# A change to a kernel

A Trainium2 kernel in raw Bass. Each change is traced through the code before it is run; then its result is given, and at the end why.

## The inputs

From the reference program:

~~~python
kernel_name = 'mk_perceiver_d4_seqx_r8_a4b21f'
~~~

The reference program's inputs, by name, type and shape:

~~~text
x: float32 [32, 64, 256]
ctx_1024: float32 [32, 128, 128]
mask_BxS2_bf1: bool [32, 128]
L0_xattn_Wq: float32 [256, 2048]
L0_xattn_Wk: float32 [128, 1024]
L0_xattn_Wv: float32 [128, 1024]
L0_xattn_Wo: float32 [2048, 256]
L0_attn_W_in: float32 [256, 256]
L0_attn_b_in: float32 [256]
L0_attn_W_gate: float32 [256, 256]
L0_attn_b_gate: float32 [256]
L0_attn_forget_lambda: float32 [256]
L0_ffn_wg: float32 [8, 256]
L0_ffn_gate_w: float32 [8, 256, 512]
L0_ffn_up_w: float32 [8, 256, 512]
L0_ffn_down_w: float32 [8, 512, 256]
L0_ffn_shared_gate_w: float32 [256, 512]
L0_ffn_shared_up_w: float32 [256, 512]
L0_ffn_shared_down_w: float32 [512, 256]
L1_xattn_Wq: float32 [256, 256]
L1_xattn_bq: float32 [256]
L1_xattn_Wk: float32 [128, 256]
L1_xattn_bk: float32 [256]
L1_xattn_Wv: float32 [128, 256]
L1_xattn_bv: float32 [256]
L1_xattn_Wkv_dca: float32 [128, 512]
L1_xattn_bkv_dca: float32 [512]
L1_xattn_qn_w: float32 [16]
L1_xattn_qn_b: float32 [16]
L1_xattn_kn_w: float32 [16]
L1_xattn_kn_b: float32 [16]
L1_xattn_kn_dca_w: float32 [16]
L1_xattn_kn_dca_b: float32 [16]
L1_xattn_Wo: float32 [256, 256]
L1_xattn_bo: float32 [256]
L1_attn_Wq: float32 [256, 256]
L1_attn_bq: float32 [256]
L1_attn_Wk: float32 [64, 256]
L1_attn_bk: float32 [64]
L1_attn_Wv: float32 [64, 256]
L1_attn_bv: float32 [64]
L1_attn_Wo: float32 [256, 256]
L1_attn_bo: float32 [256]
L1_ffn_W_r: float32 [8, 256]
L1_ffn_b_r: float32 [8]
L1_ffn_W1: float32 [1024, 256]
L1_ffn_b1: float32 [1024]
L1_ffn_W2: float32 [256, 1024]
L1_ffn_b2: float32 [256]
L1_ffn_A1: float32 [8, 8, 256]
L1_ffn_B1: float32 [8, 1024, 8]
L1_ffn_A2: float32 [8, 8, 1024]
L1_ffn_B2: float32 [8, 256, 8]
L2_xattn_Wq: float32 [256, 256]
L2_xattn_bq: float32 [256]
L2_xattn_Wk: float32 [128, 256]
L2_xattn_bk: float32 [256]
L2_xattn_Wv: float32 [128, 256]
L2_xattn_bv: float32 [256]
L2_xattn_Wkv_dca: float32 [128, 512]
L2_xattn_bkv_dca: float32 [512]
L2_xattn_qn_w: float32 [16]
L2_xattn_qn_b: float32 [16]
L2_xattn_kn_w: float32 [16]
L2_xattn_kn_b: float32 [16]
L2_xattn_kn_dca_w: float32 [16]
L2_xattn_kn_dca_b: float32 [16]
L2_xattn_Wo: float32 [256, 256]
L2_xattn_bo: float32 [256]
L2_attn_ln_w: float32 [256]
L2_attn_ln_b: float32 [256]
L2_attn_Wk: float32 [256, 256]
L2_attn_Wv: float32 [256, 256]
L2_attn_Wr: float32 [256, 256]
L2_attn_Wo: float32 [256, 256]
L2_attn_mix_k: float32 [256]
L2_attn_mix_v: float32 [256]
L2_attn_mix_r: float32 [256]
L2_attn_time_decay: float32 [256]
L2_attn_current_token_weight: float32 [256]
L2_ffn_w_gating: float32 [2, 256, 1024]
L2_ffn_w_linear: float32 [1024, 256]
L3_xattn_Wq: float32 [256, 256]
L3_xattn_bq: float32 [256]
L3_xattn_Wk: float32 [128, 256]
L3_xattn_bk: float32 [256]
L3_xattn_Wv: float32 [128, 256]
L3_xattn_bv: float32 [256]
L3_xattn_Wkv_dca: float32 [128, 512]
L3_xattn_bkv_dca: float32 [512]
L3_xattn_qn_w: float32 [16]
L3_xattn_qn_b: float32 [16]
L3_xattn_kn_w: float32 [16]
L3_xattn_kn_b: float32 [16]
L3_xattn_kn_dca_w: float32 [16]
L3_xattn_kn_dca_b: float32 [16]
L3_xattn_Wo: float32 [256, 256]
L3_xattn_bo: float32 [256]
L3_attn_W_in: float32 [1024, 256]
L3_attn_conv_w: float32 [512, 4]
L3_attn_conv_b: float32 [512]
L3_attn_W_x: float32 [160, 512]
L3_attn_W_dt: float32 [512, 128]
L3_attn_b_dt: float32 [512]
L3_attn_A_log: float32 [512, 16]
L3_attn_Dp: float32 [512]
L3_attn_W_out: float32 [256, 512]
L3_ffn_W1: float32 [7, 256, 256]
L3_ffn_Wg: float32 [7, 256, 256]
L3_ffn_W2: float32 [7, 256, 256]
L3_ffn_Ws1: float32 [256, 256]
L3_ffn_Wsg: float32 [256, 256]
L3_ffn_Ws2: float32 [256, 256]
L3_ffn_gate_w: float32 [256, 7]
L3_ffn_gate_b: float32 [7]
L3_ffn_biases: float32 [7]
~~~

## The kernel

This version passes the check below. Parts that the changes do not touch are left out, as marked.

~~~python
from contextlib import ExitStack
import numpy as np
import concourse.bass as bass
from concourse import mybir
ALU = mybir.AluOpType
ACT = mybir.ActivationFunctionType
AX = mybir.AxisListType.X
F32 = mybir.dt.float32
BF16 = mybir.dt.bfloat16
U8 = mybir.dt.uint8
I32 = mybir.dt.int32
ts = bass.ts
P = 128
B, S, D = 32, 64, 256
# ... lines 15 to 21 left out
NT = T // P
# ... lines 23 to 31 left out
def bcast(ap, axis, n):
    v = ap.unsqueeze(axis)
    shape = list(v.shape)
    shape[axis] = n
    return v.broadcast_to(shape)
def semaphores(nc, ctx, prefix, names):
    made = {n: nc.alloc_semaphore(prefix + n) for n in names.split()}
    ctx.callback(lambda: (nc.clear_and_free_semaphores(list(made.values())), nc.all_engine_barrier()))
    return made
def sb(k, ctx, name, shape, dt=F32):
    return ctx.enter_context(k.nc.sbuf_tensor(k.prefix + name, shape, dt))
# ... lines 43 to 47 left out
def layer_norm(k, src, dst, prefetch=None):
# ... lines 49 to 51 left out
    k.prefix = f"ln{k.stage}_"
    with ExitStack() as ctx:
        sem = semaphores(nc, ctx, k.prefix, "mean centred square var log rstd normed")
# ... lines 55 to 112 left out
    def __init__(self, k, ctx, sem, src, dst, banks=1, name="ln", own=None):
        self.k, self.src, self.dst, self.banks, self.ring = k, src, dst, banks, dst.shape[2] // CH
        self.sem = {f"ln_{n}": sem[f"{name}_{n}"] for n in self.STEPS.split()}
# ... lines 116 to 156 left out
class Logits:
    SEMS = " raw raw_copied logits"
    def __init__(self, k, ctx, sem, ln, w_r, slots, p_l):
        self.k, self.sem, self.ln, self.w_r, self.slots, self.p_l = k, sem, ln, w_r, slots, p_l
        self.flat = sb(k, ctx, "raw_logits", [P, 2, P])
    def products(self, pe, c):
# ... lines 163 to 170 left out
        mm.then_inc(self.sem["raw"], 1)
    def copied(self, act, c):
        act.wait_ge(self.sem["raw"], c + 1)
        if c >= 2:
            act.wait_ge(self.sem["logits"], c - 1)
        act.copy(self.flat[:, c % 2, :], self.slots[c % len(self.slots)]).then_inc(self.sem["raw_copied"], 1)
    def turned(self, pe, c):
        pe.wait_ge(self.sem["raw_copied"], c + 1)
        pe.transpose(self.p_l[:, ts(c, P)], self.flat[:, c % 2, :], self.k.ident[:, :]).then_inc(self.sem["logits"], 1)
def gated_scan(k):
    nc = k.nc
    RING = 3
    with ExitStack() as ctx:
        k.prefix = "gs_"
        sem = semaphores(nc, ctx, "gs_", "ln1 ln2 lam proj gates sig alpha asq fix logged beta drive gated scanned added" + Norm.SEMS)
# ... lines 186 to 275 left out
        def _(v):
# ... lines 277 to 279 left out
            def square(c):
# ... lines 281 to 283 left out
                v.memset(flat(alpha, c)[:, 0:H2 * CH:S], 0.0).then_inc(sem["fix"], 1)
# ... lines 285 to 315 left out
def cross_attention_wide(k):
    nc = k.nc
    NH, NG = 16, 8
    scale = float(1.0 / np.sqrt(128.0))
    with ExitStack() as ctx:
        k.prefix = "xw_"
# ... lines 322 to 348 left out
        k.prefix = "xp_"
        with ExitStack() as pre:
            sem = semaphores(nc, pre, "xp_", "merged copied")
# ... lines 352 to 358 left out
                        pe.wait_ge(sem["copied"], n - 3)
# ... lines 360 to 374 left out
                                       ACT.Copy, scale=scale).then_inc(sem["copied"], 1)
                    else:
                        act.activation(vo_h[:, 2 * n - 16:2 * n - 14, :].rearrange("p h f -> p (h f)"), p_m[:, n % 4, :],
                                       ACT.Copy).then_inc(sem["copied"], 1)
# ... lines 379 to 383 left out
        k.prefix = "xw_"
        sem = semaphores(nc, ctx, "xw_", "q_proj q_copied scored masked_scores maxed shifted exped summed recip normed turned "
# ... lines 386 to 388 left out
        prob = sb(k, ctx, "prob", [P, 2, NG, S2])
        probT = sb(k, ctx, "probT", [P, 2, NG, S2])
        ctxm = sb(k, ctx, "ctx_masked", [P, 2, 4, DC])
        nmax = sb(k, ctx, "nmax", [P, NG])
# ... lines 393 to 395 left out
        p_s = ps(k, ctx, "p_s", [P, NG, S2])
# ... lines 397 to 406 left out
        def _(pe):
# ... lines 408 to 418 left out
            def project_out(i):
                pe.wait_ge(sem["mixed_read"], 4 * i + 4)
# ... lines 421 to 425 left out
            def score(i, b, first=False):
                n = 2 * i + b
                for half in range(2):
# ... lines 429 to 433 left out
                    mm.then_inc(sem["scored"], 1)
            def mix(i, b, first=False):
                n = 2 * i + b
                pe.wait_ge(sem["masked"], n + 1)
                if not first:
                    pe.wait_ge(sem["mixed_read"], 2 * n)
                pe.wait_ge(sem["turned"], 2 * n + 2)
# ... lines 441 to 445 left out
                mm.then_inc(sem["mixed"], 1)
# ... lines 447 to 464 left out
        def _(act):
            act.preload_act_table(ACT.Exp)
            def copy_q(i, q):
                act.wait_ge(sem["q_proj"], 4 * i + q + 1)
                act.copy(qs[:, 2 * q:2 * q + 2, :, :].rearrange("p g b t -> p (g b t)"), p_q[:, q % 2, :]).then_inc(sem["q_copied"], 1)
            def exponentials(i, b):
                for half in range(2):
                    part = prob[:, b, 4 * half:4 * half + 4, :]
                    act.wait_ge(sem["shifted"], 4 * i + 2 * b + half + 1)
                    act.activation(part, part, ACT.Exp).then_inc(sem["exped"], 1)
            def mixed(i, b):
                act.wait_ge(sem["mixed"], 2 * i + b + 1)
                for h in range(2):
                    act.copy(us[:, h:NH:2, ts(b, S)].rearrange("p g (a t) -> p g a t", a=2),
                             p_u[:, 2 * h:2 * h + 2, 0:NG * QU].rearrange("p a (g t) -> p g a t", t=QU)).then_inc(sem["mixed_read"], 1)
# ... lines 480 to 495 left out
        def _(v):
# ... lines 497 to 500 left out
            def mask_scores(i, b, half):
                n, part = 2 * i + b, slice(4 * half, 4 * half + 4)
                v.wait_ge(sem["scored"], 2 * n + half + 1)
                v.tensor_tensor(prob[:, b, part, :], p_s[:, part, :], bcast(bias[:, ts(n, S2)], 1, 4), ALU.add).then_inc(sem["masked_scores"], 1)
            def shift(i, b, half):
                n, part = 2 * i + b, slice(4 * half, 4 * half + 4)
                v.wait_ge(sem["masked_scores"], 2 * n + half + 1)
                v.tensor_reduce(nmax[:, part], prob[:, b, part, :], AX, ALU.max, negate=True).then_inc(sem["maxed"], 1)
                v.wait_ge(sem["maxed"], 2 * n + half + 1)
                v.tensor_tensor(prob[:, b, part, :], prob[:, b, part, :], bcast(nmax[:, part], 2, S2), ALU.add).then_inc(sem["shifted"], 1)
            def sums(i, b):
                n = 2 * i + b
                for half in range(2):
                    part = slice(4 * half, 4 * half + 4)
                    v.wait_ge(sem["exped"], 2 * n + half + 1)
                    v.tensor_reduce(rsum[:, 0, part], prob[:, b, part, :], AX, ALU.add).then_inc(sem["summed"], 1)
                    v.wait_ge(sem["summed"], 2 * n + half + 1)
                    v.reciprocal(rsum[:, 1, part], rsum[:, 0, part]).then_inc(sem["recip"], 1)
            def turn(i, b, first=False):
                n = 2 * i + b
                for half in range(2):
                    part = slice(4 * half, 4 * half + 4)
                    v.wait_ge(sem["normed"], 2 * n + half + 1)
                    if not first:
                        v.wait_ge(sem["mixed"], n - 1)
                    v.transpose(probT[:, b, part, :].rearrange("p g s -> p (g s)"), prob[:, b, part, :].rearrange("p g s -> p (g s)")).then_inc(sem["turned"], 1)
# ... lines 527 to 551 left out
        def _(g):
            def mask_context(n):
                g.wait_ge(s_x[n % ROUND], 16 * (n // ROUND + 1))
                if n >= 2:
                    g.wait_ge(sem["mixed"], n - 1)
                g.tensor_tensor(ctxm[:, n % 2, :, :], ctxr[:, n % ROUND, :, :], bcast(maskf[:, n, :], 2, DC), ALU.mult).then_inc(sem["masked"], 1)
            mask_context(0)
            for n in range(B):
                for half in range(2):
                    part = slice(4 * half, 4 * half + 4)
                    g.wait_ge(sem["recip"], 2 * n + half + 1)
                    g.tensor_tensor(prob[:, n % 2, part, :], prob[:, n % 2, part, :], bcast(rsum[:, 1, part], 2, S2), ALU.mult).then_inc(sem["normed"], 1)
# ... lines 564 to 579 left out
def sparse_experts(k, layer, E, I, top, biases):
# ... lines 581 to 587 left out
    with ExitStack() as ctx:
        k.prefix = f"{layer}f_"
# ... lines 590 to 594 left out
        before = sb(k, ctx, "before", [P, P])
# ... lines 596 to 624 left out
        def shared_gate_up(pe, sem, p_g, p_u, c, m, first=0):
# ... lines 626 to 632 left out
        def shared_down(pe, sem, p_d, c, first=0):
# ... lines 634 to 649 left out
        def shared_add(v, sem, p_d, c, first=0):
            v.wait_ge(sem["down"], c - first + 1)
            v.tensor_tensor(k.x[:, :, ts(c, CH)], k.x[:, :, ts(c, CH)], p_d[:, :, :], ALU.add).then_inc(sem["added"], 1)
        k.prefix = f"{layer}r_"
        with ExitStack() as pre:
            sem = semaphores(nc, pre, k.prefix, "shifted exped step picked counted based numbered sorted listed lists turned copied reset gated upped silued hidden down added" + Norm.SEMS + Logits.SEMS)
# ... lines 656 to 703 left out
                    sp.wait_ge(sem["copied"], n + 1)
# ... lines 705 to 708 left out
            def _(pe):
# ... lines 710 to 726 left out
                for n in range(NT // 2):
                    if n >= 2:
                        pe.wait_ge(sem["copied"], n - 1)
# ... lines 730 to 732 left out
                    mm.then_inc(sem["turned"], 1)
# ... lines 734 to 749 left out
                        pe.wait_ge(sem["copied"], NT // 2)
# ... lines 751 to 761 left out
            def _(act):
# ... lines 763 to 775 left out
                act.wait_ge(sem["shifted"], 1)
                act.activation(pr[:, :, :], lg[:, :, :], ACT.Exp).then_inc(sem["exped"], 1)
                for n in range(NT // 2):
                    act.wait_ge(sem["turned"], n + 1)
                    act.copy(rows[:, 2 * n:2 * n + 2, :].rearrange("p t d -> p (t d)"), p_d[:, n % 2, :]).then_inc(sem["copied"], 1)
# ... lines 781 to 797 left out
            def _(v):
# ... lines 799 to 803 left out
                def soften():
# ... lines 805 to 810 left out
                    v.tensor_tensor(lg[:, :, :], logits, bcast(small[:, :], 2, E), ALU.add).then_inc(sem["shifted"], 1)
                    v.wait_ge(sem["exped"], 1)
# ... lines 813 to 941 left out
        k.prefix = f"{layer}b_"
# ... lines 943 to 946 left out
        with ExitStack() as mid:
            sem = semaphores(nc, mid, k.prefix, "turned_x x_copied gated upped silued hidden turned_h h_copied down y_copied "
# ... lines 949 to 1035 left out
            def _(act):
                act.preload_act_table(ACT.Silu)
                for b in range(NB + 1):
# ... lines 1039 to 1043 left out
                    if b >= 1:
                        act.wait_ge(sem["turned_h"], b)
                        act.copy(hT[:, (b - 1) % 2, :, :], p_h).then_inc(sem["h_copied"], 1)
# ... lines 1047 to 1072 left out
        k.prefix = f"{layer}c_"
        sem = semaphores(nc, ctx, k.prefix, "scaled combined folded")
# ... lines 1075 to 1115 left out
class PackedNorm:
# ... lines 1117 to 1121 left out
        self.sem = {n: sem[f"pn_{n}"] for n in self.STEPS.split()}
# ... lines 1123 to 1131 left out
    def copied(self, act):
        act.wait_ge(self.sem["mean"], 1)
        act.copy(self.stat[:, 0, :], self.p_stat).then_inc(self.sem["copied"], 1)
    def spread(self, pe, pair):
        pe.wait_ge(self.s_c, 16)
        pe.wait_ge(self.sem["copied"], 1)
# ... lines 1138 to 1152 left out
        pe.wait_ge(self.sem["copied"], 1)
# ... lines 1154 to 1176 left out
def cross_attention_narrow(k, layer):
# ... lines 1178 to 1183 left out
    HALF = 2 * S2
    with ExitStack() as ctx:
        k.prefix = f"{layer}x_"
        sem = semaphores(nc, ctx, k.prefix, "projected_half merged_keys merged merged_bias merged_out copied projected biased squared tallied logged inverse widened scaled ready out_bias "
                                            "zeroed valued v_main v_copied q_spread scored maxed shifted exped summed recip normed "
                                            "turned turned_read mixed mixed_read out_proj added biased_x" + PackedNorm.SEMS)
# ... lines 1190 to 1212 left out
        qx = sb(k, ctx, "qx", [P, 4, H2, 2, S])
        vx = sb(k, ctx, "vx", [P, 2, H2, 8, 2 * HD])
        prob = sb(k, ctx, "prob", [P, 4, 4, H2, S2])
        probT = sb(k, ctx, "probT", [P, H2, 4, 2, S])
        us = sb(k, ctx, "u", [P, 2, H2, P])
        nmax = sb(k, ctx, "nmax", [P, 2, 2, 4, H2])
        rsum = sb(k, ctx, "rsum", [P, 2, 4, 2, 4, H2])
        shifts = [k.vec(L + n) for n in ("qn_b", "kn_b", "kn_dca_b")]
        p_sf = ps(k, ctx, "p_s", [P, 4, CH])
        p_s = p_sf[:, :, 0:HALF].rearrange("p r (o s) -> p r o s", o=H2)
# ... lines 1223 to 1266 left out
        def _(pe):
# ... lines 1268 to 1288 left out
            def turned_before(n):
                if n >= 3:
                    pe.wait_ge(sem["turned_read"], 2 * (n - 2))
# ... lines 1292 to 1296 left out
                    pe.wait_ge(sem["copied"], 1)
                elif i == 1:
                    pe.wait_ge(sem["copied"], 3)
# ... lines 1300 to 1322 left out
                pe.wait_ge(sem["copied"], 4 if i >= 1 else 2)
# ... lines 1324 to 1337 left out
            def score(n):
                pe.wait_ge(sem["q_spread"], n + 1)
                if n % 4 == 0:
                    pe.wait_ge(sem["ready"], unit_of(KN, n // 4) + 1)
                if n >= 1:
                    pe.wait_ge(sem["shifted"], n)
                else:
                    pe.wait_ge(sem["scaled"], EARLY)
                for o in range(H2):
                    for r in range(4):
                        mm = pe.matmul(p_s[:, r, o, :], qx[32 * r:32 * r + 32, n % 4, o, :, :].rearrange("p j t -> p (j t)"),
                                       kk[32 * r:32 * r + 32, o, ts(n, S2)], start=True, stop=True, skip_group_check=True)
                mm.then_inc(sem["scored"], 1)
# ... lines 1351 to 1358 left out
            def turn(n):
# ... lines 1360 to 1362 left out
                for o in range(H2):
                    if n >= 1:
                        pe.wait_ge(sem["turned_read"], 2 * n + o - 1)
                    for r in range(4):
                        mm = pe.transpose(p_t[:, o, r, :], prob[:, n % 4, r, o, :], k.ident[:, :])
                    mm.then_inc(sem["turned"], 1)
            def mix(n):
                pe.wait_ge(sem["v_copied"], n + 1)
                if n >= 1:
                    pe.wait_ge(sem["mixed_read"], n)
                if n >= 2:
                    pe.wait_ge(sem["added"], n // 2)
                for o in range(H2):
                    pe.wait_ge(sem["turned_read"], 2 * n + o + 1)
# ... lines 1377 to 1379 left out
                mm.then_inc(sem["mixed"], 1)
            def project_out(t):
                pe.wait_ge(sem["mixed_read"], 2 * t + 2)
# ... lines 1383 to 1426 left out
            pe.wait_ge(sem["copied"], 3)
# ... lines 1428 to 1445 left out
        def _(act):
# ... lines 1447 to 1491 left out
            def step(n):
                units = at_step(n)
                if within(n, 0, B):
                    act.wait_ge(sem["shifted"], n + 1)
                    act.activation(prob[:, n % 4, :, :, :], prob[:, n % 4, :, :, :], ACT.Exp, scale=0.25).then_inc(sem["exped"], 1)
# ... lines 1497 to 1499 left out
                if within(n, 2, B + 2):
                    m = n - 2
                    act.wait_ge(sem["valued"], m + 1)
                    if m >= 2:
                        act.wait_ge(sem["mixed"], m - 1)
                    act.copy(own(m, slice(0, P)), p_v[:, 0:D].rearrange("p (g j d) -> p g j d", j=2, d=HD)).then_inc(sem["v_main"], 1)
                    act.wait_ge(sem["v_main"], m + 1)
                    act.copy(own(m, slice(0, DCA)), p_v[0:DCA, D:2 * D].rearrange("p (g j d) -> p g j d", j=2, d=HD)).then_inc(sem["v_copied"], 1)
                if within(n, 3, B + 3):
                    m = n - 3
                    act.wait_ge(sem["mixed"], m + 1)
                    if m >= 4:
                        act.wait_ge(sem["out_proj"], m // 2 - 1)
                    act.copy(us[:, m // 2 % 2, :, ts(m % 2, S)], p_o).then_inc(sem["mixed_read"], 1)
# ... lines 1514 to 1516 left out
                if within(n, 2, B + 2):
                    m = n - 2
                    for o in range(H2):
                        act.wait_ge(sem["turned"], 2 * m + o + 1)
                        if m >= 1:
                            act.wait_ge(sem["mixed"], m)
                        act.copy(probT[:, o, :, :, :].rearrange("p r j t -> p (r j t)"), p_t[:, o, :, :].rearrange("p r q -> p (r q)")).then_inc(sem["turned_read"], 1)
# ... lines 1524 to 1529 left out
            act.copy(wkc[:, :, :].rearrange("p a f -> p (a f)"), p_sf[:, 1, :]).then_inc(sem["copied"], 1)
            act.wait_ge(sem["merged_bias"], 1)
            act.copy(bc[:, :, :], p_c).then_inc(sem["copied"], 1)
# ... lines 1533 to 1535 left out
            act.copy(wqc[:, :, :].rearrange("p a f -> p (a f)"), p_sf[:, 0, :]).then_inc(sem["copied"], 1)
# ... lines 1537 to 1543 left out
            act.copy(bo2[:, :, :], p_b).then_inc(sem["copied"], 1)
# ... lines 1545 to 1553 left out
        def _(v):
# ... lines 1555 to 1559 left out
            def step(n):
                if within(n, 0, B):
                    v.wait_ge(sem["scored"], n + 1)
                    for m, (s0, s1) in enumerate(SEG):
                        mx = v.tensor_reduce(nmax[:, n % 2, m, :, :], p_s[:, :, :, s0:s1], AX, ALU.max, negate=True)
                    mx.then_inc(sem["maxed"], 1)
# ... lines 1566 to 1568 left out
                if within(n, 0, B):
                    v.wait_ge(sem["maxed"], n + 1)
                    if n >= 4:
                        v.wait_ge(sem["turned"], 2 * n - 6)
                    for m, (s0, s1) in enumerate(SEG):
                        sub = v.tensor_tensor(prob[:, n % 4, :, :, s0:s1], p_s[:, :, :, s0:s1], bcast(nmax[:, n % 2, m, :, :], 3, s1 - s0), ALU.add)
                    sub.then_inc(sem["shifted"], 1)
                if n < H2:
                    out_bias_of(n)
                if within(n, 1, B + 1):
                    m = n - 1
                    v.wait_ge(sem["exped"], n)
                    for seg, (s0, s1) in enumerate(SEG):
                        total = v.tensor_reduce(rsum[:, 0, m % 4, seg, :, :], prob[:, m % 4, :, :, s0:s1], AX, ALU.add)
                    total.then_inc(sem["summed"], 1)
                    v.wait_ge(sem["summed"], n)
                    v.reciprocal(rsum[:, 1, m % 4, :, :, :], rsum[:, 0, m % 4, :, :, :]).then_inc(sem["recip"], 1)
# ... lines 1586 to 1593 left out
                v.wait_ge(sem["copied"], 2)
# ... lines 1595 to 1616 left out
        def _(g):
# ... lines 1618 to 1629 left out
            def spread_q(n):
                if n % 8 == 0:
                    g.wait_ge(sem["ready"], unit_of(QN, n // 8) + 1)
                if n >= 4:
                    g.wait_ge(sem["scored"], n - 3)
                g.tensor_tensor(qx[:, n % 4, :, :, :], bcast(q[:, :, ts(n, S)], 2, 2), bcast(bcast(k.half_of[:, :], 1, H2), 3, S), ALU.mult).then_inc(sem["q_spread"], 1)
            def step(n):
                if within(n, 1, B + 1):
                    m = n - 1
                    g.wait_ge(sem["recip"], n)
                    for seg, (s0, s1) in enumerate(SEG):
                        scaled = g.tensor_tensor(prob[:, m % 4, :, :, s0:s1], prob[:, m % 4, :, :, s0:s1], bcast(rsum[:, 1, m % 4, seg, :, :], 3, s1 - s0), ALU.mult)
# ... lines 1642 to 1645 left out
                if n + 2 < B:
                    spread_q(n + 2)
            g.wait_ge(sem["copied"], 4)
# ... lines 1649 to 1653 left out
            spread_q(0)
            spread_q(1)
# ... lines 1656 to 1664 left out
def self_attention(k):
# ... lines 1666 to 1670 left out
    with ExitStack() as ctx:
        k.prefix = "sa_"
        wq = sb(k, ctx, "wq", [P, H2, D])
        wk = sb(k, ctx, "wk", [P, H2, D])
        wv = sb(k, ctx, "wv", [P, H2, S])
        wo = sb(k, ctx, "wo", [P, W, D])
        bvb = sb(k, ctx, "bv", [P, S])
# ... lines 1678 to 1689 left out
        k.prefix = "sap_"
        with ExitStack() as pre:
            sem = semaphores(nc, pre, k.prefix, "proj copied valued v_read v_turned zeroed")
# ... lines 1693 to 1695 left out
            p_v = ps(k, pre, "p_v", [P, 2, 2, 4, S])
            block = pre.enter_context(nc.Block())
            @block.tensor
            def _(pe):
                def values(half):
                    for a in range(H2):
                        for j in range(2):
                            mm = pe.matmul(p_vc[ts(j, S), half, :], wv[:, a, :], k.h[:, a, ts(2 * half + j, CH)], start=a == 0, stop=a == H2 - 1, skip_group_check=True)
# ... lines 1704 to 1711 left out
                        pe.wait_ge(sem["copied"], 2 * (c - 1) + n + 1)
# ... lines 1713 to 1719 left out
                for c in range(NCH):
                    project(c, 0, wq)
                    project(c, 1, wk)
                    if c < 2:
                        turn_values(c)
            @block.scalar
            def _(act):
                for half in range(2):
                    act.wait_ge(sem["valued"], half + 1)
                    act.copy(v_cols[:, half, :], p_vc[:, half, :]).then_inc(sem["v_read"], 1)
                with act.Fori(0, NCH) as c:
                    for n, (dst, b) in enumerate(((q, k.vec(L + "bq")), (kk, k.vec(L + "bk")))):
                        act.wait_ge(sem["proj"], 2 * c + n + 1)
                        for o in range(H2):
                            i = act.activation(dst[:, o, ts(c, CH)], p_p[:, n, o, :], ACT.Identity, bias=b[:, o:o + 1])
                        i.then_inc(sem["copied"], 1)
            @block.gpsimd
            def _(g):
                g.memset(vt[:, :, :, :, :], 0.0).then_inc(sem["zeroed"], 1)
                g.wait_ge(sem["zeroed"], 1)
                for b in range(2):
                    g.memset(vt[ts(b, S), :, :, b, W:W + 1], 1.0)
            @block.vector
            def _(v):
                v.wait_ge(sem["zeroed"], 1)
                v.wait_ge(s_w, 128)
                for half in range(2):
                    v.wait_ge(sem["v_turned"], half + 1)
                    for b in range(2):
                        v.tensor_tensor(vt[ts(b, S), ts(half, NT // 2), :, b, 0:W], p_v[ts(b, S), half, :, :, :].rearrange("p c t (n d) -> p (c t) n d", d=W),
# ... lines 1750 to 1761 stand in the diff
            p_m = ps(k, mid, "p_m", [P, 4, P])
            p_o = ps(k, mid, "p_o", [P, 4, 4, 2, WX])
            block = mid.enter_context(nc.Block())
            @block.tensor
            def _(pe):
                def score(i):
# ... lines 1768 to 1773 stand in the diff
                                for r in range(4):
                                    mm = pe.matmul(p_s[:, r, 2 * o + gp, b, :], qx[32 * r:32 * r + 32, i % 2, o, b, 2 * gp:2 * gp + 2, :].rearrange("p g t -> p (g t)"),
                                                   kk[32 * r:32 * r + 32, o, ts(2 * i + b, S)], start=True, stop=True, skip_group_check=True)
                    mm.then_inc(sem["scored"], 1)
                def turn(i):
                    pe.wait_ge(sem["exped"], i + 1)
                    for m in range(4):
                        if 4 * i + m >= 2:
                            pe.wait_ge(sem["turned_read"], 4 * i + m - 1)
                        for r in range(4):
                            mm = pe.transpose(p_t[:, m % 2, r, :], prob[:, i % 2, r, m, :, :].rearrange("p b s -> p (b s)"), k.ident[:, :])
                        mm.then_inc(sem["turned"], 1)
                def mix(i):
                    if i >= 1:
                        pe.wait_ge(sem["mixed_read"], i)
                    for m in range(4):
                        pe.wait_ge(sem["turned_read"], 4 * i + m + 1)
                        for r in range(4):
                            mm = pe.matmul(p_m[32 * r:32 * r + 32, m, :], vt[:, i, 4 * (m // 2) + r, :, :].rearrange("p b d -> p (b d)"), probT[:, m, r, :],
                                           start=True, stop=True, skip_group_check=True)
                    mm.then_inc(sem["mixed"], 1)
                def turn_back(i):
                    pe.wait_ge(sem["mixed_read"], i + 1)
                    if i >= 1:
                        pe.wait_ge(sem["weighed"], i)
                    for m in range(4):
                        mm = pe.transpose(p_o[:, m, :, :, :].rearrange("p r b d -> p (r b d)"), oT[:, m, :], k.ident[:, :])
                    mm.then_inc(sem["returned"], 1)
                warm = p_t[:, 0, :, :].rearrange("p r q -> p (r q)")
                keep_warm(pe, k, warm, 3)
                score(0)
                keep_warm(pe, k, warm, 4)
                for i in range(NT):
                    if i + 1 < NT:
                        score(i + 1)
                    turn(i)
                    if i >= 1:
                        turn_back(i - 1)
                    mix(i)
                turn_back(NT - 1)
# ... lines 1814 to 1840 stand in the diff
                    v.wait_ge(sem["recip"], i + 1)
                    for b in range(2):
                        part = v.tensor_tensor(ox[:, :, i, b, :, :].rearrange("p d m r -> p (m r) d"), p_o[:, :, :, b, 0:W].rearrange("p m r d -> p (m r) d"),
                                               bcast(rsum[:, :, :, b].rearrange("p m r -> p (m r)"), 2, W), ALU.mult)
                    part.then_inc(sem["weighed"], 1)
                soft(0, 0, free=False)
                soft(1, 1, free=False)
                with v.Fori(1, NT // 2) as j:
                    for u in range(2):
                        soft(2 * j + u, u)
                        weigh(2 * j + u - 2)
                weigh(NT - 2)
                weigh(NT - 1)
            @block.gpsimd
            def _(g):
                def spread_q(i, u):
                    for o in range(H2):
# ... lines 1858 to 1869 stand in the diff
        bo = k.vec(L + "bo")
        block = ctx.enter_context(nc.Block())
        @block.tensor
        def _(pe):
            for o in range(H2):
                for d in range(W):
                    for c in range(4):
                        rows = slice(32 * c, 32 * c + 32)
                        mixed = ox[rows, d, :, :, :, :].rearrange("p t b (o g) r -> p (t b o) r g", o=2)
                        mm = pe.matmul(p_y[:, o, c, :], wo[rows, d, ts(o, P)], mixed, start=d == 0, stop=d == W - 1, skip_group_check=True)
                mm.then_inc(sem["out_proj"], 1)
            pe.wait_ge(sem["added"], 1)
            keep_warm(pe, k, p_y[:, 0, 0, :], 3)
        @block.vector
        def _(v):
            for o in range(H2):
                v.wait_ge(sem["out_proj"], o + 1)
                xv = k.x[:, o, :].rearrange("p (n c) -> p c n", c=4)
                v.scalar_tensor_tensor(out=xv, in0=p_y[:, o, :, :], scalar=bo[:, o:o + 1], in1=xv, op0=ALU.add, op1=ALU.add).then_inc(sem["added"], 1)
def lora_moe(k):
    nc = k.nc
    L = "L1_ffn_"
    E, R, F = 8, 8, 1024
    ER, M, ROWS = E * R, F // P, 2 * E + 2
    with ExitStack() as ctx:
        k.prefix = "lm_"
        w_r = sb(k, ctx, "w_r", [P, H2, 32])
        br = sb(k, ctx, "br", [P, E])
        w1 = sb(k, ctx, "w1", [P, H2, F])
        w2 = sb(k, ctx, "w2", [P, M, D])
        a1 = sb(k, ctx, "a1", [P, H2, P])
# ... lines 1901 to 1913 left out
        PART = F8_WIDE // NCH
# ... lines 1915 to 1931 left out
        k.prefix = "lmf_"
        with ExitStack() as pre:
            sem = semaphores(nc, pre, k.prefix, "cleared low low_copied shifted exped step picked turned routed selected weights_read rest_read" + Norm.SEMS + Logits.SEMS)
# ... lines 1935 to 1954 left out
            def _(pe):
# ... lines 1956 to 1959 left out
                def turn(c):
# ... lines 1961 to 1965 left out
                    mm.then_inc(sem["turned"], 1)
# ... lines 1967 to 1987 left out
                lo.turned(pe, 0)
# ... lines 1989 to 1991 left out
                lo.turned(pe, 1)
                lo.products(pe, 2)
                low(2)
                lo.turned(pe, 2)
                lo.products(pe, 3)
                low(3)
                lo.turned(pe, 3)
# ... lines 1999 to 2012 left out
            def _(act):
                def low_copied(c):
                    act.wait_ge(sem["low"], c + 1)
                    act.copy(z[:, ts(c, CH)], p_k[:, c, :]).then_inc(sem["low_copied"], 1)
                def routed(c):
                    act.wait_ge(sem["turned"], c + 1)
                    act.copy(rT[:, ts(c, CH)], p_n[:, c % 2, :]).then_inc(sem["routed"], 1)
                def weights(c):
                    act.wait_ge(sem["selected"], c + 1)
                    act.copy(wb[:, 0, ts(c, CH)], p_k[:, 2, :])
                    act.copy(wb[:, 1, ts(c, CH)], p_k[:, 3, :]).then_inc(sem["weights_read"], 1)
# ... lines 2024 to 2040 left out
                act.wait_ge(sem["shifted"], 1)
                act.activation(pr[:, :, :], lg[:, :, :], ACT.Exp).then_inc(sem["exped"], 1)
# ... lines 2043 to 2051 left out
            def _(v):
# ... lines 2053 to 2068 left out
                chain(v.tensor_reduce(small[:, :], vals[:, :, :], AX, ALU.max, negate=True))
                v.tensor_tensor(lg[:, :, :], vals[:, :, :], bcast(small[:, :], 2, E), ALU.add).then_inc(sem["shifted"], 1)
                v.wait_ge(sem["exped"], 1)
                chain(v.tensor_reduce(small[:, :], pr[:, :, :], AX, ALU.add))
# ... lines 2073 to 2077 left out
                for j in range(2):
                    chain(v.tensor_tensor(big[:, :, :], pr[:, :, :], ohs[:, j, :, :], ALU.mult))
                    chain(v.tensor_reduce(res[:, :, 2 * E + j], big[:, :, :], AX, ALU.add))
# ... lines 2081 to 2087 left out
        k.prefix = "lmm_"
        sem = semaphores(nc, ctx, k.prefix, "first second gelued weighed summed low2 out z2 outer added f8_step")
# ... lines 2090 to 2098 left out
        def _(pe):
# ... lines 2100 to 2103 left out
            for c in range(NCH):
# ... lines 2105 to 2113 left out
                def third(m):
                    for j in range(2):
                        pe.wait_ge(sem["weighed"], 2 * (n + m) + j + 1)
# ... lines 2117 to 2139 left out
        def _(act):
            act.preload_act_table(ACT.Gelu_apprx_tanh)
            act.sem_inc(sem["gelued"], 4)
            with act.Fori(0, NCH) as c:
# ... lines 2144 to 2153 left out
        def _(v):
# ... lines 2155 to 2157 left out
            with v.Fori(0, NCH) as c:
                n = M * c
                for m in range(M):
                    raw = f8_raw[:, ts(c, PART)]
                    if m == 2:
                        v.tensor_scalar(f8_ex[:, :].bitcast(I32), raw.bitcast(I32), 0x7F800000, None, ALU.bitwise_and).then_inc(sem["f8_step"], 1)
                        v.wait_ge(sem["f8_step"], 4 * c + 1)
                        v.tensor_scalar(f8_mg[:, :], f8_ex[:, :], FP8_MIN_NORMAL, FP8_MAGIC, ALU.max, ALU.mult).then_inc(sem["f8_step"], 1)
                    elif m == 4:
                        v.wait_ge(sem["f8_step"], 4 * c + 2)
                        v.tensor_tensor(f8_ex[:, :], raw, f8_mg[:, :], ALU.add).then_inc(sem["f8_step"], 1)
# ... lines 2169 to 2173 left out
                    for j in range(2):
                        v.wait_ge(sem["gelued"], 2 * (n + m) + j + 5)
                        v.tensor_tensor(hh[:, m % 2, j, :], hh[:, m % 2, j, :], wb[:, j, ts(c, CH)], ALU.mult).then_inc(sem["weighed"], 1)
                    v.wait_ge(sem["weighed"], 2 * (n + m) + 2)
# ... lines 2178 to 2183 left out
def time_mixing(k):
    nc = k.nc
    L = "L2_attn_"
    S1 = S + 1
    N = H2 * CH
    with ExitStack() as ctx:
        k.stage += 1
        k.prefix = "tm_"
        sem = semaphores(nc, ctx, k.prefix, "pad affine diff mixed proj kept decay constant joined shifts exps scanned den num "
                                            "values weighed ln_in logged inverse fused out added" + Norm.SEMS + Norm.SEMS2)
# ... lines 2194 to 2198 left out
        mx = sb(k, ctx, "mixed", [P, 3, H2, CH])
# ... lines 2200 to 2219 left out
        def tok(ap):
            return ap.rearrange("p (o b t) -> p (o b) t", o=H2, t=S)
        def keys(c):
            return kp[:, c % 2, :, :, 1:S1].rearrange("p o b t -> p (o b) t")
        prev, now = (mt[:, :, :, n:n + S].rearrange("p o b t -> p (o b) t") for n in range(2))
# ... lines 2225 to 2231 left out
        def _(pe):
            def project(c, n):
                pe.wait_ge(sem["mixed"], 3 * c + n + 1)
# ... lines 2235 to 2278 left out
        def _(act):
            def affine(c):
                act.wait_ge(sem["lm_normed"], c + 1)
                if c >= 2:
                    act.wait_ge(sem["mixed"], 3 * (c - 1))
                for o in range(H2):
                    i = act.activation(yp[:, c % 2, o, :, 1:S1], y0[:, o, ts(c % 2, CH)].rearrange("p (b t) -> p b t", t=S), ACT.Identity,
                                       scale=ln_w[:, o:o + 1], bias=ln_b[:, o:o + 1])
                i.then_inc(sem["affine"], 1)
            def keep(c, n):
                for o in range(H2):
                    act.wait_ge(sem["proj"], H2 * (3 * c + n) + o + 1)
                    if n == 0:
                        i = act.copy(kp[:, c % 2, o, :, 1:S1], p_p[:, o, :].rearrange("p (b t) -> p b t", t=S))
                    elif n == 1:
                        if c >= 2:
                            act.wait_ge(sem["weighed"], 2 * (c - 1))
                        i = act.copy(vv[:, c % 2, o, :], p_p[:, o, :])
# ... lines 2297 to 2358 left out
        def _(v):
            def mix(c):
                v.wait_ge(sem["affine"], c + 1)
                if c >= 2:
                    v.wait_ge(sem["mixed"], 3 * (c - 1))
                v.tensor_tensor(tok(flat(diff[:, c % 2, :, :])), yp[:, c % 2, :, :, 1:S1].rearrange("p o b t -> p (o b) t"),
                                yp[:, c % 2, :, :, 0:S].rearrange("p o b t -> p (o b) t"), ALU.subtract).then_inc(sem["diff"], 1)
                v.wait_ge(sem["diff"], c + 1)
                for n in range(3):
                    if c >= 1:
                        v.wait_ge(sem["proj"], H2 * (3 * (c - 1) + n + 1))
                    for o in range(H2):
                        i = v.scalar_tensor_tensor(out=mx[:, n, o, :].rearrange("p (b t) -> p b t", t=S), in0=diff[:, c % 2, o, :].rearrange("p (b t) -> p b t", t=S),
                                                   scalar=mixes[n][:, o:o + 1], in1=yp[:, c % 2, o, :, 0:S], op0=ALU.mult, op1=ALU.add)
                    i.then_inc(sem["mixed"], 1)
# ... lines 2374 to 2393 left out
            for c in range(NCH):
# ... lines 2395 to 2406 left out
                for o in range(H2):
                    i = v.scalar_tensor_tensor(out=latest[:, ts(o, CH)].rearrange("p (b t) -> p b t", t=S), in0=kp[:, c % 2, o, :, 1:S1], scalar=cur[:, o:o + 1],
                                               in1=mt[:, o, :, 0:S], op0=ALU.add, op1=ALU.max)
# ... lines 2410 to 2417 left out
                v.tensor_tensor(prod[:, 0, :], expo[1], flat(vv[:, c % 2, :, :]), ALU.mult).then_inc(sem["weighed"], 1)
# ... lines 2419 to 2421 left out
                v.wait_ge(sem["weighed"], 2 * c + 1)
# ... lines 2423 to 2425 left out
                v.tensor_tensor(prod[:, 1, :], expo[3], flat(vv[:, c % 2, :, :]), ALU.mult).then_inc(sem["weighed"], 1)
# ... lines 2427 to 2432 left out
                v.wait_ge(sem["weighed"], 2 * c + 2)
# ... lines 2434 to 2448 left out
def gated_fp8(k):
# ... lines 2450 to 2456 left out
    with ExitStack() as ctx:
        k.stage += 1
        k.prefix = "f8_"
        sem = semaphores(nc, ctx, k.prefix, "h_exponent h_magic h_moved h_rounded proj copied gelued product exponent magic moved rounded out unloaded residual" + Norm.SEMS)
# ... lines 2461 to 2470 left out
        mv = sb(k, ctx, "moved", [P, 2, CH])
# ... lines 2472 to 2483 left out
                    pe.wait_ge(sem["copied"], 2 * (m - 1))
# ... lines 2485 to 2516 left out
        def _(act):
# ... lines 2518 to 2527 left out
            for m in range(2 * NP):
# ... lines 2529 to 2534 left out
                act.copy(gb[:, m % 2, :], p_g[:, m % 2, 0, :]).then_inc(sem["copied"], 1)
                act.copy(ub[:, n % 2, m % 2, :], p_g[:, m % 2, 1, :]).then_inc(sem["copied"], 1)
                act.wait_ge(sem["copied"], 2 * m + 1)
                act.activation(ge[:, n % 2, m % 2, :], gb[:, m % 2, :], ACT.Gelu_apprx_tanh).then_inc(sem["gelued"], 1)
        @block.vector
        def _(v):
# ... lines 2541 to 2554 left out
            def round_pair(n):
                v.wait_ge(sem["gelued"], 2 * n + 2)
                v.wait_ge(sem["copied"], 4 * n + 4)
                if n >= 1:
                    v.wait_ge(sem["moved"], n)
# ... lines 2560 to 2568 left out
                v.tensor_tensor(mv[:, :, :], ac[:, :, :], mg[:, :, :], ALU.add).then_inc(sem["moved"], 1)
                v.wait_ge(sem["moved"], n + 1)
# ... lines 2571 to 2601 left out
def state_space(k):
# ... lines 2603 to 2605 left out
    CT = CH // 2
    NC2 = T // CT
    RING, QUARTER = 4, 4
    ROWS, PARTS = BC_ROWS, BC_PARTS
# ... lines 2610 to 2614 left out
    with ExitStack() as ctx:
        k.prefix = "ss_"
# ... lines 2617 to 2632 left out
        rows = nc.dram_tensor("ss_bc_rows", (NC2, 2 * N, CT), F32, kind="Internal").ap()
        s_rows = nc.alloc_semaphore("ss_rows_stored")
        s_bc = [nc.alloc_semaphore(f"ss_bc_loaded{n}") for n in range(N // QUARTER)]
        def load_bc(sp, c, part):
            first, last = PARTS[part], PARTS[part + 1]
            sp.dma_start(bcs[:, first:last, :].rearrange("p r t -> p (r t)"),
                         rows[c, first:last].rearrange("r t -> (r t)").partition_broadcast(P)).then_inc(s_bc[part], 16)
        k.stage += 1
        k.prefix = "ssp_"
        with ExitStack() as pre:
            sem = semaphores(nc, pre, k.prefix, "zeroed xp xp_read tap convolved xc zp z ranked dt_copied bc_copied turned turn_copied stepped "
# ... lines 2644 to 2684 left out
            def _(pe):
# ... lines 2686 to 2723 left out
                def turn(c):
                    pe.wait_ge(sem["bc_copied"], c + 1)
                    pe.transpose(p_b[:, 1, :], bcq[:, c, :], k.ident[:, :]).then_inc(sem["turned"], 1)
# ... lines 2727 to 2752 left out
            def _(act):
# ... lines 2754 to 2769 left out
                def ranks(c):
# ... lines 2771 to 2773 left out
                    act.copy(dt[:, :], p_r[:, :]).then_inc(sem["dt_copied"], 1)
                    act.wait_ge(sem["ranked"], 2 * c + 2)
                    act.copy(bcq[:, c, :], p_b[:, 0, :]).then_inc(sem["bc_copied"], 1)
# ... lines 2777 to 2782 left out
                def turned(c):
                    act.wait_ge(sem["turned"], c + 1)
                    act.copy(bT[:, c, :], p_b[:, 1, :]).then_inc(sem["turn_copied"], 1)
# ... lines 2786 to 2856 left out
        k.prefix = "ssm_"
        sem = semaphores(nc, ctx, k.prefix, "decayed driven_g driven_t input starts scanned weighed_v weighed_g summed gated out added "
                                            "turned turn_copied diagonal")
        RING_W, LAG = 5, 2
        u = sb(k, ctx, "u", [P, 2, E4, CT])
        uT = sb(k, ctx, "uT", [P, 2, 2, CH])
        more = sb(k, ctx, "weighed", [P, RING_W - RING, E4 * CT])
        drive = [k.h[:, a, ts(b, E4 * CT)] for a in range(H2) for b in range(2)]
        weighed = [k.ctxT[:, ts(a, E4 * CT)] for a in range(RING)] + [more[:, a, :] for a in range(RING_W - RING)]
# ... lines 2866 to 2872 left out
        NT_, NG = len(on_tensor), len(on_gpsimd)
# ... lines 2874 to 2898 left out
        def _(pe):
# ... lines 2900 to 2907 left out
            def turn(c, b):
# ... lines 2909 to 2914 left out
                mm.then_inc(sem["turned"], 1)
# ... lines 2916 to 2956 left out
        def _(act):
# ... lines 2958 to 2965 left out
            def turned(c, b):
                i = 2 * c + b
                act.wait_ge(sem["turned"], i + 1)
                if c >= 2:
                    act.wait_ge(sem["driven_t"], NT_ * (c - 1))
                act.copy(uT[:, c % 2, b, :], p_t[:, :]).then_inc(sem["turn_copied"], 1)
# ... lines 2972 to 2997 left out
        def _(g):
            def begin(c):
                if c >= 2:
                    g.wait_ge(sem["turned"], 2 * (c - 1))
# ... lines 3002 to 3025 left out
        def _(v):
# ... lines 3027 to 3032 left out
            for n in range(TOTAL):
# ... lines 3034 to 3042 left out
                if s in on_gpsimd:
                    if n >= RING_W:
                        v.wait_ge(sem["summed"], n - RING_W + 1)
                    v.tensor_tensor_scan(weighed[n % RING_W], factor, term, 0.0, ALU.mult, ALU.add).then_inc(sem["scanned"], 1)
# ... lines 3047 to 3063 left out
    k.prefix = ""
# ... lines 3065 to 3256 left out
~~~

## The check

Each version is built for the chip and then run in the instruction-level simulator with its race detector on. The run must end, and the outputs must be finite and agree with the reference within bounds. A version can fail by a data race, a semaphore race, a deadlock, NaN or inf, wrong values, a read of memory that it has not written, or a refusal by the build. The simulator fills memory that was never written with NaN and refuses most reads of bytes that still belong to an earlier tile. The race detector takes semaphore waits and drains, with what follows from them, as order. Queue order serves between TensorE's matmuls and transposes, except in the row-tile case below; on another engine it does not order a compute instruction's write after an earlier compute instruction's read, whatever the distance. It also counts as data races, when nothing orders them, two engines on one PSUM bank and 32-partition quadrant, reads included; two matmuls from different row tiles of one tiling mode into one bank and quadrant; and two Pool instructions in which different Q7 cores both read or both write the same 16 partitions, the cores being counted from each operand's start partition. A wait on an engine's compute instruction covers its earlier compute instructions. Most reads of SBUF or PSUM bytes last written under another tensor's name are refused, padding included.

## Change 1, to the kernel above

~~~diff
--- before.py
+++ after.py
@@ -1750,12 +1750,13 @@
                                         bcast(bvb[ts(b, S), :].rearrange("p (n d) -> p n d", d=W), 1, NT // 2), ALU.add)
         k.prefix = "sam_"
         with ExitStack() as mid:
-            sem = semaphores(nc, mid, k.prefix, "q_spread scored maxed shifted exped turned turned_read mixed mixed_read returned recip weighed")
+            sem = semaphores(nc, mid, k.prefix, "q_spread scored copied maxed shifted moved exped turned turned_read mixed mixed_read returned recip weighed")
             qx = sb(k, mid, "qx", [P, 2, H2, 2, 4, S])
             prob = sb(k, mid, "prob", [P, 2, 4, 4, 2, S])
+            raw = sb(k, mid, "raw", [P, 4, 2, S])
             probT = sb(k, mid, "probT", [P, 4, 4, P])
             oT = sb(k, mid, "oT", [P, 4, P])
-            nmax = sb(k, mid, "nmax", [P, 4, 8])
+            nmax = sb(k, mid, "nmax", [P, 2, 4, 8])
             rsum = sb(k, mid, "rsum", [P, 4, 4, 2])
             p_s = ps(k, mid, "p_s", [P, 4, 4, 2, S])
             p_t = ps(k, mid, "p_t", [P, 2, 4, P])
@@ -1768,6 +1769,7 @@
                     pe.wait_ge(sem["q_spread"], i + 1)
                     if i >= 1:
                         pe.wait_ge(sem["shifted"], i)
+                        pe.wait_ge(sem["copied"], i)
                     for o in range(H2):
                         for gp in range(2):
                             for b in range(2):
@@ -1814,27 +1816,40 @@
             @block.scalar
             def _(act):
                 act.preload_act_table(ACT.Exp)
-                def tile(i, u):
+                def copy_raw(i, free=True):
+                    act.wait_ge(sem["scored"], i + 1)
+                    if free:
+                        act.wait_ge(sem["moved"], i)
+                    act.copy(raw[:, :, :, :], p_s[:, 3, :, :, :]).then_inc(sem["copied"], 1)
+                def tile(i, u, last=False):
                     act.wait_ge(sem["shifted"], i + 1)
+                    act.wait_ge(sem["moved"], i + 1)
                     act.activation(prob[:, u, :, :, :, :], prob[:, u, :, :, :, :], ACT.Exp, scale=scale).then_inc(sem["exped"], 1)
+                    if not last:
+                        copy_raw(i + 1)
                     for m in range(4):
                         act.wait_ge(sem["turned"], 4 * i + m + 1)
                         act.copy(probT[:, m, :, :], p_t[:, m % 2, :, :]).then_inc(sem["turned_read"], 1)
                     act.wait_ge(sem["mixed"], i + 1)
                     act.copy(oT[:, :, :], p_m[:, :, :]).then_inc(sem["mixed_read"], 1)
-                with act.Fori(0, NT // 2) as j:
+                copy_raw(0, free=False)
+                with act.Fori(0, NT // 2 - 1) as j:
                     for u in range(2):
                         tile(2 * j + u, u)
+                tile(NT - 2, 0)
+                tile(NT - 1, 1, last=True)
             @block.vector
             def _(v):
                 def soft(i, u, free=True):
                     v.wait_ge(sem["scored"], i + 1)
-                    v.tensor_reduce(nmax[:, :, :], p_s[:, :, :, :, :].rearrange("p r m b s -> p r (m b) s"), AX, ALU.max, negate=True).then_inc(sem["maxed"], 1)
+                    if free:
+                        v.wait_ge(sem["moved"], i - 1)
+                    v.tensor_reduce(nmax[:, u, :, :], p_s[:, :, :, :, :].rearrange("p r m b s -> p r (m b) s"), AX, ALU.max, negate=True).then_inc(sem["maxed"], 1)
                     v.wait_ge(sem["maxed"], i + 1)
                     if free:
                         v.wait_ge(sem["turned"], 4 * i - 4)
-                    v.tensor_tensor(prob[:, u, :, :, :, :].rearrange("p r m b s -> p (r m b) s"), p_s[:, :, :, :, :].rearrange("p r m b s -> p (r m b) s"),
-                                    bcast(nmax[:, :, :].rearrange("p r m -> p (r m)"), 2, S), ALU.add).then_inc(sem["shifted"], 1)
+                    v.tensor_tensor(prob[:, u, 0:3, :, :, :].rearrange("p r m b s -> p (r m b) s"), p_s[:, 0:3, :, :, :].rearrange("p r m b s -> p (r m b) s"),
+                                    bcast(nmax[:, u, 0:3, :].rearrange("p r m -> p (r m)"), 2, S), ALU.add).then_inc(sem["shifted"], 1)
                 def weigh(i):
                     v.wait_ge(sem["returned"], i + 1)
                     v.reciprocal(rsum[:, :, :, :], p_o[:, :, :, :, W]).then_inc(sem["recip"], 1)
@@ -1858,12 +1873,24 @@
                         last = g.tensor_tensor(qx[:, u, o, :, :, :], bcast(q[:, o, ts(i, P)].rearrange("p (b t) -> p b t", b=2), 2, 4),
                                                bcast(bcast(k.head_of4[:, :], 1, 2), 3, S), ALU.mult)
                     last.then_inc(sem["q_spread"], 1)
+                def move(i, u, free=True):
+                    g.wait_ge(sem["copied"], i + 1)
+                    g.wait_ge(sem["maxed"], i + 1)
+                    if free:
+                        g.wait_ge(sem["turned"], 4 * i - 4)
+                    g.tensor_tensor(prob[:, u, 3, :, :, :].rearrange("p m b s -> p (m b) s"), raw[:, :, :, :].rearrange("p m b s -> p (m b) s"),
+                                    bcast(nmax[:, u, 3, :], 2, S), ALU.add).then_inc(sem["moved"], 1)
                 spread_q(0, 0)
                 spread_q(1, 1)
-                with g.Fori(1, NT // 2) as j:
+                for u in range(2):
+                    move(u, u, free=False)
+                    spread_q(2 + u, u)
+                with g.Fori(1, NT // 2 - 1) as j:
                     for u in range(2):
-                        g.wait_ge(sem["scored"], 2 * j + u - 1)
-                        spread_q(2 * j + u, u)
+                        move(2 * j + u, u)
+                        spread_q(2 * j + u + 2, u)
+                move(NT - 2, 0)
+                move(NT - 1, 1)
         k.prefix = "sao_"
         sem = semaphores(nc, ctx, k.prefix, "out_proj added")
         p_y = ps(k, ctx, "p_y", [P, H2, 4, CH])
~~~

### Trace

1. Hunks in the diff's order.
 - Semaphore list: gains `copied` and `moved`.
 - Buffers: `raw` is [P, 4, 2, S], 2048 bytes per partition. `nmax` grows from 32 to 64 floats, indexed by slot `u`.
 - TensorE `score(i)`: also waits `copied >= i` for i >= 1.
 - ScalarE: new `copy_raw(i)` reads `p_s[:, 3]` and writes `raw`. `tile` also waits `moved`, and calls `copy_raw(i + 1)` after the exponential. The loop runs NT//2 - 1 trips, and two tiles are peeled off.
 - VectorE `soft`: waits `moved >= i - 1` when free, reduces all of `p_s` into `nmax[:, u]`, and shifts only rows 0:3.
 - Pool: new `move(i, u)` writes `prob[:, u, 3]` from `raw` and `nmax[:, u, 3, :]`. `spread_q` for tile i + 2 now follows `move` for tile i.

2. Sizes and banks. `p_s` is [P, 4, 4, 2, S] in fp32, with S = 64. One r index spans 4*2*64 = 512 floats = 2048 bytes, which is one bank. So `p_s` holds four banks, with r = 0..3 each in its own, and `p_s[:, 3, :, :, :]` is the whole fourth bank on all four quadrants. PSUM allocation is unchanged. SBUF grows by 2048 + 128 bytes; the total cannot be formed from the printed lines, and the growth is small.

3. Operand legality. ScalarE reading PSUM and writing SBUF is allowed. Pool's `move` has operands `raw`, `nmax` and `prob`, all in SBUF, so the bar on Pool reaching PSUM is not met. Shapes: `prob[:, u, 3]` becomes [P, 8, 64], `raw` becomes [P, 8, 64], and the broadcast of `nmax[:, u, 3, :]` is [P, 8, 64]. VectorE's shift is [P, 24, 64] on all three operands.

4. First writes. `raw` is written by `copy_raw(i)` before `move(i)` reads it, through `g.wait_ge(sem["copied"], i + 1)`. `nmax[:, u, 3]` is written by the reduce, and `g.wait_ge(sem["maxed"], i + 1)` covers it. Row 3 of `prob` is written by `move`, and the exponential waits `moved >= i + 1`. No read here meets unwritten bytes.

5. Counts, with T = 32*64 = 2048 and NT = 16. ScalarE: `copy_raw(0)`, then tiles 0..13 in seven trips, each copying i + 1 (1..14). `tile(14, 0)` copies 15, and `tile(15, 1, last=True)` copies nothing, so there are 16 copies. Pool: moves 0 and 1 with spreads 2 and 3; j = 1..6 gives moves 2..13 and spreads 4..15; then moves 14 and 15. Spreads number 2 + 2 + 12 = 16 and moves 16. All counts match the waits.

6. Could the new waits close a cycle? Tile 0: spreads 0 and 1 run, and `score(0)` gives `scored` 1. The reduce and shift give `maxed` 1 and `shifted` 1, and `copy_raw(0)` gives `copied` 1. `move(0)` gives `moved` 1, then the exponential gives `exped` 1. `copy_raw(1)` needs `scored` 2. TensorE issues `score(1)` before `turn(0)`, and it needs `q_spread` 2, `shifted` 1 and `copied` 1, all present. ScalarE then reads the transposes of tile 0.
 Middle trip, i = 6: `copy_raw(7)` needs `scored` 8, hence `q_spread` 8. `spread_q(7, 1)` stands after `move(5)`, which needs `turned` 16, i.e. tiles 0..3. All of that is earlier. At the end `copy_raw(15)` needs spread 15, after `move(13)`, and `move(13)` needs `turned` 48, tiles 0..11. No cycle.

7. Buffer reuse. Is `qx[:, u]` overwritten while `score(i)` reads it? `spread_q(i + 2)` follows `move(i)`, whose `copied >= i + 1` wait rests on ScalarE's `scored >= i + 1`. That closes it for slot i % 2. Is `raw` overwritten early? `copy_raw(i)` waits `moved >= i`, so `move(i - 1)` is complete. Is `nmax[:, u]` overwritten early? The reduce for i waits `moved >= i - 1`, so `move(i - 2)` is complete, and `scored >= i + 1` implies `shifted >= i`, so VectorE's own read two tiles back is complete. `prob` row 3 is rewritten after `turned >= 4i - 4`, which covers tile i - 2.

8. TensorE writes against the new reader. `score(i + 1)` waits `shifted >= i + 1` and `copied >= i + 1`, so bank 3 is neither being copied nor reduced when it is rewritten. That pair is ordered.

9. The two readers of bank 3 remain. ScalarE: `act.wait_ge(sem["scored"], i + 1)`, optionally `act.wait_ge(sem["moved"], i)`, then `act.copy(raw..., p_s[:, 3, :, :, :])`. VectorE: `v.wait_ge(sem["scored"], i + 1)`, optionally `moved >= i - 1`, then `v.tensor_reduce(nmax[:, u, :, :], p_s[:, :, :, :, :]...)`, which still covers r = 3. Does any wait order them?
 - i = 0: `copy_raw(0, free=False)` has only `scored >= 1`. `soft(0, 0, free=False)` has only `scored >= 1`. Neither waits on `maxed` or `copied` from the other side.
 - i = 1: the copy follows the exponential of tile 0 and `moved >= 1`. Those imply `maxed` 1, not `maxed` 2. The reduce waits `scored >= 2` alone.
 - i = 7: the copy has `scored` 8 and `moved` 7, which reaches back to reduce 6. The reduce has `scored` 8 and `moved` 6, which reaches back to copy 5. Reduce 7 and copy 7 stay unordered.
 - i = 15: same form.
 `maxed` is waited on only by VectorE after its reduce and by Pool. `copied` is waited on only by TensorE and Pool, after the fact. Nothing closes this.

10. Does a read against a read count? The Trainium skill's PSUM page says two engines on one bank and quadrant collide with reads against reads included, ScalarE with VectorE among the measured pairs, and the check says the same. The reduce streams 2048 elements per partition at about one per cycle, roughly 2 µs, and for tile 0 both engines are released by the same increment. The shift reads only banks 0..2, so it does not meet the copy.

11. Weighing. Counts, shapes, slot reuse and the wait graph hold, so no hang, unwritten read or wrong arithmetic is visible. The unordered pair on bank 3 recurs on every tile and exists from tile 0, whatever the schedule. The forecast is that the race detector reports a PSUM bank conflict between ScalarE's `copy_raw(0)` and VectorE's reduce in `soft(0, 0)`.

Verdict before the run: it fails with a data race (chance of passing: 4 in 100).

### Result

The version failed with a data race.

~~~text
PsumBankConflict: PSUM bank conflict (core 0): Activation READ(sam_p_s) and the earlier DVE READ(sam_p_s) both use PSUM bank 3, partitions 0-31, and nothing orders them: the earlier instruction is DVE instruction #951 and engine Activation is only synchronized with DVE instructions through #950.
Prior Instruction I-11591 : DVE TensorReduce wait:S[sam_scored]>=1 out=[dt.float32@sam_nmax_set:[[64, 128], [1, 32]]] in=[dt.float32@sam_p_s_set:[[2048, 128], [64, 32], [1, 64]]] op=AluOpType.max axis=AxisListType.X negate=True  update:S[sam_maxed]++1
Current Instruction I-11491 : ACT TensorCopy wait:S[sam_scored]>=1 out=[dt.float32@sam_raw_set:[[512, 128], [1, 512]]] in=[dt.float32@sam_p_s_set+1536:[[2048, 128], [1, 512]]]  update:S[sam_copied]++1
  F
~~~

## Trying a fix

Step 9 found this fault. DVE I-11591, the reduce behind `sam_maxed`, and ACT I-11491, the copy at offset 1536, both wait only `sam_scored` >= 1 and read bank 3. A repair can order each pair; `copy_raw` waiting for `maxed` keeps the reduce whole and covers every tile.

~~~diff
--- before.py
+++ after.py
@@ -1819,4 +1819,5 @@
                 def copy_raw(i, free=True):
                     act.wait_ge(sem["scored"], i + 1)
+                    act.wait_ge(sem["maxed"], i + 1)
                     if free:
                         act.wait_ge(sem["moved"], i)
~~~

Copy i now follows reduce i, and reduce i + 1 already follows copy i through `score(i + 1)`, so both directions on bank 3 are ordered. The new risk is a cycle: `copy_raw(i + 1)` needs reduce i + 1, which stands after `weigh(i - 2)`. That rests on `mixed_read` i - 1, already given by earlier tiles, so no cycle appears. No space or count changes. A second race hidden by the first remains possible but looks unlikely. Chance of passing: 90 in 100.

The patched version passed the check.

The run confirms that the added wait removes the reported conflict and that no further failure shows in the simulator; the patched version was not run on a chip. The patch cures the fault: the copy of tile i now follows reduce i, and the split of the shift between VectorE and Pool stays. It gives up the overlap of each copy with its own tile's reduce. The printed lines show no other place to mend.

## Why change 1 failed

The deciding rule is in the check's text and in the PSUM page of the Trainium skill: two engines on one bank and quadrant conflict, reads included. In the passing kernel, VectorE alone read `p_s` in this loop, so its reduce and shift had no reader on another engine to be ordered against.

A chip could be harmed too, where the two reads overlap in time in bank 3: the skill reports `PSUM_COLLISION`, status 1004 and mostly wrong data for overlapping ScalarE and VectorE reads (not run here).

The trace in hindsight. The forecast was right. Step 9 decided it, with the bank arithmetic from step 2 and the rule for two reads from step 10. One detail of step 9 falls short: at i = 7 the reduce's waits reach back to copy 6, not only to copy 5, because `scored` 8 rests on `score(7)`, which waits `copied` 7. Copy 7 and reduce 7 stay unordered all the same.

The counts of step 5 hold on recounting: 16 copies, 16 moves and 16 spreads. So does the end of step 6: `move(13)` needs `turned` 48, which is tiles 0..11. Step 5's NT = 16 takes T as 32*64, whose definition is left out.

The patched version keeps the same Pool order, `raw` reuse and spread order, and its pass bears out in the simulator what steps 6 and 7 argued about a hang and slot reuse. The trace named no second fault.

To carry over. When part of a PSUM read moves to another engine, list every remaining read by another engine of that bank and quadrant, reductions over the whole tensor included, and find what orders each against the new reader; unordered reads of one bank and quadrant by two engines conflict.
